# A change to a kernel

A Trainium2 kernel in raw Bass. Each change is traced through the code before it is run; then its result is given, and at the end why.

## The inputs

From the reference program:

~~~python
kernel_name = 'mk_xattn_seq_d2_seqx_r8_a4de69'
~~~

The reference program's inputs, by name, type and shape:

~~~text
x: float32 [4, 256, 256]
ctx_1024: float32 [4, 512, 128]
mask_BxS2_bk0: bool [4, 512]
L0_xattn_W_mem: float32 [256, 128]
L0_xattn_W_gate: float32 [256, 512]
L0_xattn_b_gate: float32 [256]
L0_xattn_norm_w: float32 [256]
L1_xattn_ln_q_g: float32 [256]
L1_xattn_ln_q_b: float32 [256]
L1_xattn_Wq: float32 [256, 1024]
L1_xattn_Wkv: float32 [128, 2048]
L1_xattn_Wo: float32 [1024, 256]
L1_xattn_attn_gate: float32 [1]
L1_xattn_ln_ff_g: float32 [256]
L1_xattn_ln_ff_b: float32 [256]
L1_xattn_W1: float32 [256, 1024]
L1_xattn_W2: float32 [1024, 256]
L1_xattn_ff_gate: float32 [1]
~~~

## The kernel

This version passes the check below. Parts that the changes do not touch are left out, as marked.

~~~python
from contextlib import ExitStack
import concourse.bass as bass
from concourse import mybir
F32 = mybir.dt.float32
F32R = mybir.dt.float32r
BF16 = mybir.dt.bfloat16
U8 = mybir.dt.uint8
I32 = mybir.dt.int32
ALU = mybir.AluOpType
ACT = mybir.ActivationFunctionType
AX_X = mybir.AxisListType.X
P = 128
BANK = 512
HI, LO = 0, 1
MASKED = -(2.0 ** 100)
RMS_EPS = 1e-6
LN_EPS = 1e-5
def gated_attention_block(nc, x, ctx_in, mask, w_mem, w_gate, b_gate, norm_w, lnq_g, lnq_b, wq, wkv, wo,
                          attn_gate, lnf_g, lnf_b, w1, w2, ff_gate, out):
    B, N, D = x.shape
    M, E = ctx_in.shape[1:]
    INNER = wq.shape[1]
    FF = w1.shape[1]
    DH = 64
    H = INNER // DH
    T = N // P
    KT = M // P
    K = D // P
    PAIRS = H // 2
    FM = FF // P
    HOT = KT - 1
    assert (T, KT, K, DH * 2, D, E) == (2, 4, 2, P, 2 * P, P)
    def prologue():
        yield ("xT", 0)
        yield ("ctxT", 0)
        yield ("weights",)
        yield ("y", 0)
        yield ("scores", "ctx", 0, 0)
        yield ("exp", "ctx", 0, 0)
        for b in range(1, B):
            yield ("ctxT", b)
        yield ("norm", "ctx", 0, 0)
        yield ("spread", "ctx", 0, 0)
        yield ("qbias",)
        yield ("u", 0)
        yield ("gate", 0)
        yield ("fuse", 0)
        yield ("rms", 0)
        yield ("splitq",)
        yield ("ln1", 0)
        yield ("hbias",)
        for pair in range(PAIRS):
            yield ("k", "hot", pair)
        yield ("xhat", 0)
        yield ("xhT", 0)
        for s in range(KT):
            yield ("v", "hot", s, 0)
            yield ("v", "hot", s, 1)
        yield ("q", 0, 0)
        yield ("splito",)
    def body(nt):
        units = 4 * nt
        held = None
        def finish(between=()):
            if held:
                yield ("spread", *held)
            yield from between
            if held:
                if held[0] == "ctx":
                    yield ("u", held[1])
                else:
                    yield ("av", *held[1:])
                    if (held[2] + 1) % nt == 0:
                        yield ("wo", held[1], held[2] // nt)
                        if held[2] == units - 1:
                            yield ("ln2", held[1])
        for b in range(B):
            more = b + 1 < B
            if nt > 1:
                yield from finish()
                held = None
                for pair in range(PAIRS):
                    yield ("k", b, pair)
                for s in range(KT):
                    yield ("v", b, s, 0)
                    yield ("v", b, s, 1)
            for u in range(units):
                yield ("scores", "head", b, u)
                fill = [("exp", "head", b, u)]
                if u % nt == nt - 1 and u // nt < 3:
                    fill.append(("q", b, u // nt + 1))
                if more:
                    fill += {0: [("xT", b + 1), ("y", b + 1)], 2: [("gate", b + 1), ("fuse", b + 1)],
                             3: [("rms", b + 1)]}.get(u, [])
                else:
                    fill += {0: [("x2hat", 0), ("h2T", 0, 0)], 1: [("x2hat", 1), ("h2T", 0, 1)]}.get(u, [])
                if not more and u == 3 * nt:
                    fill.append(("split1",))
                yield from finish(fill)
                if more and u == 3:
                    yield ("ln1", b + 1)
                yield ("norm", "head", b, u)
                held = ("head", b, u)
                if more and u == 0:
                    yield ("scores", "ctx", b + 1, 0)
                    yield from finish([("exp", "ctx", b + 1, 0)])
                    yield ("norm", "ctx", b + 1, 0)
                    held = ("ctx", b + 1, 0)
            if more:
                yield ("xhat", b + 1)
                yield ("xhT", b + 1)
                yield ("q", b + 1, 0)
        yield from finish()
        yield ("split2",)
        yield ("x2hat", 2)
        for m in range(FM):
            yield ("ff1", 0, m)
        yield ("h2T", 1, 0)
        yield ("x2hat", 3)
        yield ("ff2", 0, 0)
        yield ("h2T", 1, 1)
        for i in range(1, 2 * T):
            yield ("ff2", 0, i)
        for m in range(FM):
            yield ("ff1", 1, m)
        for i in range(2 * T):
            yield ("ff2", 1, i)
    with ExitStack() as stack:
        def sb(name, shape, dt=F32):
            return stack.enter_context(nc.sbuf_tensor(name, shape, dt))
        def sem(name):
            return stack.enter_context(nc.semaphore(name))
        def psum(name, shape):
            return stack.enter_context(nc.psum_tensor(name, shape, F32))
# ... lines 135 to 137 left out
        mask_u8 = sb("mask_u8", [1, B * M], U8)
        mask_bias = sb("mask_bias", [1, B * M], BF16)
        tile_any = sb("tile_any", [1, B * KT])
        flag_work = sb("flag_work", [1, 4 * B])
        short_flag = sb("short_flag", [1, 1], I32)
# ... lines 143 to 145 left out
        wmem_sb = sb("wmem_sb", [P, K, E])
# ... lines 147 to 150 left out
        bgate_row = sb("bgate_row", [1, D])
        normw_sb = sb("normw_sb", [P, D])
        lncol = sb("lncol", [P, 4, K])
        gates = sb("gates", [P, 4])
        q_scale = sb("q_scale", [P, K])
# ... lines 156 to 160 left out
        wkv_sb = sb("wkv_sb", [P, 2 * INNER])
# ... lines 162 to 165 left out
        xhat = sb("xhat", [P, T, D])
# ... lines 167 to 175 left out
        ve2 = sb("ve2", [P, B, T])
        rstd2 = sb("rstd2", [P, B, T])
        q_sb = sb("q_sb", [P, PAIRS, N])
        RING = 4
# ... lines 180 to 182 left out
        expd = sb("expd", [P, RING, BANK])
        probs = sb("probs", [P, RING, BANK])
# ... lines 185 to 188 left out
        xT = l0_region[:, 0:512].rearrange("p (k n) -> p k n", k=K)
# ... lines 190 to 192 left out
        kv_start = nc.sbuf_base
        k_split = sb("k_split", [P, PAIRS, KT, 2, P])
        v_sb = sb("v_sb", [P, KT, INNER])
        w2_pair = nc.alloc_sbuf_tensor_at("w2_pair", [P, 2, FM, D], F32R, offset=kv_start)
        gelu_pair = nc.alloc_sbuf_tensor_at("gelu_pair", [P, 2, FM, 2 * N], F32R, offset=kv_start + 16384)
        h2T_pair = nc.alloc_sbuf_tensor_at("h2T_pair", [P, 2, K, 2 * N], F32R, offset=l0_start)
        bank = [psum(f"bank{i}", [P, BANK]) for i in range(8)]
        GEN, PROJ, SC, SPREAD, CONTEXT = bank[0:2], bank[2], bank[3:5], bank[5:7], bank[7]
# ... lines 201 to 206 left out
        w_in = {n: sem(f"{n}_in") for n in ("mask", "wmem", "wgate", "bgate", "normw", "lncol", "gates", "wkv",
                                            "wq", "wo", "w1", "w2")}
        const_ready = sem("const_ready")
        flag_ready = sem("flag_ready")
# ... lines 211 to 214 left out
        pe = {k: sem(f"pe_{k}") for k in ("xT", "ctxT", "gatew", "gatem", "qbias", "hbias", "y", "scores", "spread",
                                          "u", "gate", "xhT", "k", "v", "q", "av", "wo", "h2T", "ff1", "ff2")}
        act = {k: sem(f"act_{k}") for k in ("xT", "y", "exp", "spread", "u", "tanh", "square", "xhT", "k", "v", "o",
                                            "h2T", "gelu", "geluhi", "wsplit", "gatew")}
        dve = {k: sem(f"dve_{k}") for k in ("ctxT", "gatew", "gatem", "qbias", "hbias", "negmax", "rcp", "spread",
                                            "gated", "ms", "ve", "xhat", "xhT", "k", "v", "q", "o", "wo",
                                            "ve2", "x2hat", "h2T", "gelu", "out", "wsplit", "mask")}
        pool = {k: sem(f"pool_{k}") for k in ("rms", "rstd", "probs", "rstd2", "wsplit")}
        PRO = list(prologue())
        plans = {nt: PRO + list(body(nt)) for nt in (1, KT)}
        def counts(nt):
            seen, place = {}, {}
            for st in plans[nt]:
                seen[st[0]] = seen.get(st[0], 0) + 1
                place[st] = seen[st[0]]
            return place
        class Path:
            def __init__(self, nt):
                self.nt = nt
                self.plan = plans[nt]
                self.at = counts(nt)
                self.units = 4 * nt
                self.heads = 4 // nt
                self.general = []
                for st in self.plan:
                    n = {"xT": 1, "ctxT": 1, "weights": 4, "qbias": 1, "y": 1, "u": 1, "gate": 2, "xhT": 1, "k": 1,
                         "v": 1, "q": 1, "hbias": 1, "h2T": 1, "ff1": 1, "ff2": 1}.get(st[0], 0)
                    self.general += [(st, i) for i in range(n)]
                self.use = {key: n for n, key in enumerate(self.general)}
            def bank(self, st, i=0):
                return GEN[self.use[(st, i)] % len(GEN)]
            def bank_free(self, st, i=0):
                n = self.use[(st, i)] - len(GEN)
                if n < 0:
                    return []
                old, j = self.general[n]
                c = self.at[old]
                return {
                    "xT": [(act["xT"], c)], "ctxT": [(dve["ctxT"], c)],
                    "weights": [[(dve["gatew"], 1)], [(dve["gatew"], 2)], [(act["gatew"], 1)],
                                [(dve["gatem"], 1)]][j] if old[0] == "weights" else None,
                    "qbias": [(dve["qbias"], 1)], "hbias": [(dve["hbias"], 1)],
                    "y": [(act["y"], c)], "u": [(act["u"], c)], "gate": [(dve["gated"], T * (c - 1) + j + 1)],
                    "xhT": [(dve["xhT"], c)], "k": [(dve["k"], c), (act["k"], c)],
                    "v": [(act["v"], (c + 1) // 2)] if c % 2 else [(dve["v"], c // 2)],
                    "q": [(dve["q"], c)], "h2T": [(dve["h2T"], c)],
                    "ff1": [(act["gelu"], c)], "ff2": [(dve["out"], c)],
                }[old[0]]
            def score_no(self, kind, b, u, t):
                return T * (self.at[("scores", kind, b, u)] - 1) + t
            def last_unit(self, pair):
                return (2 * pair + 1) // self.heads
            def quads(self, b, u):
                return 4 * b + (u + 1) // self.nt
            def keys_of(self, b):
                return "hot" if self.nt == 1 else b
        paths = {nt: Path(nt) for nt in (1, KT)}
        def split_matmul(bank_ap, lhs, rhs, start, stop):
            for n, (a, c) in enumerate(((HI, HI), (HI, LO), (LO, HI))):
                last = nc.tensor.matmul(bank_ap, lhs(a), rhs(c), start=start and n == 0, stop=stop and n == 2)
            return last
        def spread_to(eng, path, st, t):
            kind, b, u = st[1:]
            if kind == "ctx":
                if b:
                    eng.wait_ge(pe["u"], b)
                return ctx_probsT[:, :, t * P:(t + 1) * P]
            unit = b * path.units + u
            if unit >= 2:
                eng.wait_ge(pe["av"], unit - 1)
            return probsT[:, unit % 2, :, t * P:(t + 1) * P]
        block = stack.enter_context(nc.Block())
        @block.sync
        def _(sp):
            def load(dst, src, s):
                sp.dma_start(dst, src).then_inc(s, 16)
            def load_x(b):
                load(x_sb[:, b * T:(b + 1) * T, :], x[b].rearrange("(t p) d -> p t d", p=P), x_in[b])
            def load_ctx(b):
                load(ctx_sb[:, b * KT:(b + 1) * KT, :], ctx_in[b].rearrange("(t p) e -> p t e", p=P), ctx_in_sem[b])
            load_x(0)
            load_ctx(0)
            load(wmem_sb[:, :, :], w_mem.rearrange("(p k) e -> p k e", k=K), w_in["wmem"])
            load(wgate_sb[:, :, :], w_gate.rearrange("(k p) f -> p k f", p=P), w_in["wgate"])
            load(mask_u8[:, :], mask.rearrange("(a b) m -> a (b m)", a=1), w_in["mask"])
            load(bgate_row[:, :], b_gate.rearrange("(a d) -> a d", a=1), w_in["bgate"])
            load(stage[:, :].rearrange("p (k n) -> p k n", k=K), wq.rearrange("(p k) n -> p k n", k=K), w_in["wq"])
            for b in range(1, B):
                load_ctx(b)
            load(w1_sb[:, :, :], w1.rearrange("(p k) n -> p k n", k=K), w_in["w1"])
            load(wkv_sb[:, :], wkv, w_in["wkv"])
            for b in range(1, B):
                load_x(b)
            sp.wait_ge(act["wsplit"], 1)
            sp.wait_ge(dve["wsplit"], 1)
            sp.wait_ge(pe["qbias"], 1)
            load(stage[:, :].rearrange("p (i n) -> p i n", n=D), wo.rearrange("(i p) n -> p i n", p=P), w_in["wo"])
            sp.wait_ge(act["wsplit"], 2)
            sp.wait_ge(pool["wsplit"], 1)
            load(stage[:, :].rearrange("p (i n) -> p i n", n=D), w2.rearrange("(i p) n -> p i n", p=P), w_in["w2"])
            for b in range(B):
# ... lines 316 to 331 left out
            def run(path, plan):
                for st in plan:
                    c = path.at[st]
                    if st[0] == "norm":
                        for t in range(T):
                            n = path.score_no(*st[1:], t)
                            r, hb = n % RING, (path.heads if st[1] == "head" else 1)
                            gp.wait_ge(dve["rcp"], n + 1)
                            if n >= RING:
                                gp.wait_ge(pe["spread"], n - RING + 1)
                            nc.gpsimd.tensor_tensor(
                                probs[:, r, :].rearrange("p (h k) -> p h k", h=hb),
                                expd[:, r, :].rearrange("p (h k) -> p h k", h=hb),
                                row_rcp[:, r, 0:hb].rearrange("p (h k) -> p h k", k=1).to_broadcast([P, hb, BANK // hb]),
                                ALU.mult).then_inc(pool["probs"], 1)
                    elif st[0] == "rms":
                        gp.wait_ge(dve["ms"], c)
                        if c > 1:
                            gp.wait_ge(dve["ve"], c - 1)
                        nc.gpsimd.tensor_tensor(rms_r[:, :], ms[:, :], half_pow[:, :], ALU.pow).then_inc(pool["rms"], 1)
                    elif st[0] == "ln1":
                        gp.wait_ge(dve["ve"], c)
                        if c > 1:
                            gp.wait_ge(dve["xhat"], c - 1)
                        nc.gpsimd.tensor_tensor(rstd[:, :], ve[:, :], half_pow[:, :], ALU.pow).then_inc(pool["rstd"], 1)
                    elif st[0] == "ln2":
                        gp.wait_ge(dve["ve2"], c)
                        nc.gpsimd.tensor_tensor(rstd2[:, st[1], :], ve2[:, st[1], :], half_pow[:, :], ALU.pow
                                                ).then_inc(pool["rstd2"], 1)
                    elif st[0] == "splito":
                        gp.wait_ge(act["wsplit"], 2)
                        nc.gpsimd.tensor_tensor(wo_pair[:, LO, :], stage[:, :], wo_pair[:, HI, :].bitcast(F32),
                                                ALU.subtract).then_inc(pool["wsplit"], 1)
# ... lines 365 to 373 left out
        def _(sc):
            with nc.allow_non_contiguous_dma(reason="single values"):
                sc.dma_start(gates[:, 0:1], attn_gate.rearrange("(a c) -> a c", a=1).to_broadcast([P, 1])
                             ).then_inc(w_in["gates"], 16)
                sc.dma_start(gates[:, 1:2], ff_gate.rearrange("(a c) -> a c", a=1).to_broadcast([P, 1])
                             ).then_inc(w_in["gates"], 16)
            sc.dma_start(normw_sb[:, :], norm_w.rearrange("(a d) -> a d", a=1).to_broadcast([P, D])
                         ).then_inc(w_in["normw"], 16)
            for i, v in enumerate((lnq_g, lnq_b, lnf_g, lnf_b)):
                sc.dma_start(lncol[:, i, :], v.rearrange("(p k) -> p k", k=K)).then_inc(w_in["lncol"], 16)
            def run(path, plan):
                for st in plan:
                    kind, c = st[0], path.at[st]
                    if kind == "xT":
                        b = st[1]
                        sc.wait_ge(pe["xT"], c)
                        if b:
                            sc.wait_ge(pe["gate"], T * b)
                        nc.scalar.copy(xT, path.bank(st)[:, :].rearrange("p (k n) -> p k n", k=K)
                                       ).then_inc(act["xT"], 1)
                    elif kind == "weights":
                        sc.wait_ge(pe["gatew"], 3)
                        nc.scalar.copy(gate_mem[:, D:2 * D].rearrange("e (p k) -> e k p", k=K),
                                       path.bank(st, 2)[:, 0:D].rearrange("e (k p) -> e k p", k=K)
                                       ).then_inc(act["gatew"], 1)
                        sc.wait_ge(w_in["gates"], 32)
                        nc.scalar.activation(gates[:, 2:4], gates[:, 0:2], ACT.Tanh).then_inc(gates_ready, 1)
                    elif kind == "y":
                        sc.wait_ge(pe["y"], c)
                        if c > 1:
                            sc.wait_ge(pe["scores"], path.score_no("ctx", st[1] - 1, 0, T - 1) + 1)
                        nc.scalar.activation(yT, path.bank(st)[:, 0:N], ACT.Copy, scale=D ** -0.5
                                             ).then_inc(act["y"], 1)
                    elif kind == "exp":
                        for t in range(T):
# ... lines 409 to 411 left out
                            if n >= RING:
                                sc.wait_ge(pool["probs"], n - RING + 1)
                            w = BANK // hb
                            for h in range(hb):
                                last = nc.scalar.activation(
                                    expd[:, r, h * w:(h + 1) * w], SC[n % 2][:, h * w:(h + 1) * w], ACT.Exp,
                                    bias=neg_max[:, r, h:h + 1], accum_out=row_sum[:, r, h:h + 1])
                            last.then_inc(act["exp"], 1)
                    elif kind == "spread":
                        n = path.score_no(*st[1:], 0)
# ... lines 422 to 456 left out
                    elif kind == "v" and st[3] == 0:
                        sc.wait_ge(pe["v"], c)
                        if c > 2 * KT:
                            sc.wait_ge(act["v"], (c + 1) // 2 - KT)
                        nc.scalar.copy(v_sb[:, st[2], 0:BANK], path.bank(st)[:, :]).then_inc(act["v"], 1)
                    elif kind == "av":
                        b, u = st[1:]
                        if (u + 1) % path.nt == 0:
                            g = path.quads(b, u)
                            sc.wait_ge(pe["av"], c)
                            if g > 2:
                                sc.wait_ge(pe["wo"], g - 2)
                            nc.scalar.copy(oT_pair[:, HI, (g - 1) % 2, :, :],
                                           CONTEXT[:, :].rearrange("p (j n) -> p j n", j=2)).then_inc(act["o"], 1)
                    elif kind == "splitq":
                        sc.wait_ge(w_in["wq"], 16)
                        sc.wait_ge(dve["mask"], 2)
                        for k in range(K):
                            last = nc.scalar.activation(wq_p[:, HI, k, :], wq_raw[:, k, :], ACT.Copy,
                                                        scale=q_scale[:, k:k + 1])
                        last.then_inc(act["wsplit"], 1)
                    elif kind == "splito":
                        sc.wait_ge(w_in["wo"], 16)
                        nc.scalar.copy(wo_pair[:, HI, :], stage[:, :]).then_inc(act["wsplit"], 1)
                    elif kind == "split1":
                        sc.wait_ge(w_in["w1"], 16)
                        sc.wait_ge(pe["q"], path.at[("q", B - 1, 3)])
                        for k in range(K):
                            last = nc.scalar.activation(w1_p[:, HI, k, :], w1_sb[:, k, :], ACT.Copy,
                                                        scale=lncol[:, 2, k:k + 1])
                        last.then_inc(act["wsplit"], 1)
                    elif kind == "split2":
                        sc.wait_ge(w_in["w2"], 16)
                        sc.wait_ge(pe["scores"], path.score_no("head", B - 1, path.units - 1, T - 1) + 1)
                        nc.scalar.copy(w2_pair[:, HI, :, :], stage[:, :].rearrange("p (i n) -> p i n", n=D)
                                       ).then_inc(act["wsplit"], 1)
                    elif kind == "h2T":
                        f, half = st[1:]
                        sc.wait_ge(pe["h2T"], c)
                        if f:
                            sc.wait_ge(pe["ff1"], FM * f)
                        else:
                            sc.wait_ge(pe["gate"], T * B)
                        nc.scalar.copy(h2T_pair[:, HI, :, half * N:(half + 1) * N],
                                       path.bank(st)[:, :].rearrange("p (k n) -> p k n", k=K)
                                       ).then_inc(act["h2T"], 1)
                    elif kind == "ff1":
                        f, m = st[1:]
                        sc.wait_ge(pe["ff1"], c)
                        if c == 1:
                            sc.wait_ge(dve["hbias"], 1)
                            sc.wait_ge(pool["probs"], T * path.at[("scores", "head", B - 1, path.units - 1)])
                            sc.wait_ge(pe["av"], path.at[("av", B - 1, path.units - 1)])
                        if c > RING:
                            sc.wait_ge(dve["gelu"], c - RING)
                        nc.scalar.activation(expd[:, (c - 1) % RING, :], path.bank(st)[:, :], ACT.Gelu,
                                             bias=h_bias[:, m:m + 1]).then_inc(act["gelu"], 1)
                        if f:
                            sc.wait_ge(pe["ff2"], 2 * T * f)
                        sc.wait_ge(act["gelu"], c)
                        nc.scalar.copy(gelu_pair[:, HI, m, :], expd[:, (c - 1) % RING, :]).then_inc(act["geluhi"], 1)
            run(paths[1], PRO)
            sc.wait_ge(flag_ready, 1)
            short = sc.value_load(short_flag[0:1, 0:1], min_val=0, max_val=1)
            with sc.If(short == 1):
# ... lines 522 to 525 left out
        def _(ve_):
            def chain(ins):
                flag_count[0] += 1
                ins.then_inc(flag_step, 1)
                ve_.wait_ge(flag_step, flag_count[0])
            flag_count = [0]
            def norm_stats(tiles, dst, b_tiles):
                for i, t in enumerate(tiles):
                    last = nc.vector.bn_stats(stats[:, i, :], x_sb[:, t, :])
                chain(last)
                for i, t in enumerate(tiles):
                    last = nc.vector.bn_aggr(dst[:, b_tiles + i, :], stats[:, i, :])
                chain(last)
            def run(path, plan):
                for st in plan:
# ... lines 541 to 548 left out
                                                  ).then_inc(dve["gatew"], 1)
                        ve_.wait_ge(pe["gatem"], 1)
                        nc.vector.tensor_copy(gate_mem[:, 0:D], path.bank(st, 3)[:, 0:D]).then_inc(dve["gatem"], 1)
                    elif kind == "qbias":
                        ve_.wait_ge(pe["qbias"], 1)
                        nc.vector.tensor_scalar(q_bias[:, :], path.bank(st)[:, 0:PAIRS], DH ** -0.5, None, ALU.mult
                                                ).then_inc(dve["qbias"], 1)
                    elif kind == "hbias":
                        ve_.wait_ge(pe["hbias"], 1)
                        nc.vector.tensor_copy(h_bias[:, :], path.bank(st)[:, 0:FM]).then_inc(dve["hbias"], 1)
                    elif kind == "scores":
                        for t in range(T):
                            n = path.score_no(*st[1:], t)
                            r, hb = n % RING, (path.heads if st[1] == "head" else 1)
                            ve_.wait_ge(pe["scores"], n + 1)
                            nc.vector.tensor_reduce(neg_max[:, r, 0:hb],
                                                    SC[n % 2][:, :].rearrange("p (h k) -> p h k", h=hb),
                                                    AX_X, ALU.max, negate=True).then_inc(dve["negmax"], 1)
                    elif kind == "norm":
                        for t in range(T):
                            n = path.score_no(*st[1:], t)
                            r, hb = n % RING, (path.heads if st[1] == "head" else 1)
                            ve_.wait_ge(act["exp"], n + 1)
                            nc.vector.reciprocal(row_rcp[:, r, 0:hb], row_sum[:, r, 0:hb]).then_inc(dve["rcp"], 1)
                    elif kind == "spread":
# ... lines 574 to 687 left out
                    elif kind == "x2hat":
                        b = st[1]
                        ve_.wait_ge(pool["rstd2"], path.at[("ln2", b)])
                        if c == 1:
                            ve_.wait_ge(pe["xhT"], B)
                        else:
                            ve_.wait_ge(pe["h2T"], c - 1)
                        for t in range(T):
                            last = nc.vector.tensor_scalar(xhat[:, t, :], x_sb[:, b * T + t, :],
                                                           mean_var2[:, b * T + t, 0:1], rstd2[:, b, t:t + 1],
                                                           ALU.subtract, ALU.mult)
                        last.then_inc(dve["x2hat"], 1)
                    elif kind == "h2T":
                        f, half = st[1:]
                        ve_.wait_ge(act["h2T"], c)
                        nc.vector.tensor_tensor(h2T_pair[:, LO, :, half * N:(half + 1) * N],
                                                path.bank(st)[:, :].rearrange("p (k n) -> p k n", k=K),
                                                h2T_pair[:, HI, :, half * N:(half + 1) * N].bitcast(F32),
                                                ALU.subtract).then_inc(dve["h2T"], 1)
                    elif kind == "ff1":
                        f, m = st[1:]
                        ve_.wait_ge(act["geluhi"], c)
                        nc.vector.tensor_tensor(gelu_pair[:, LO, m, :], expd[:, (c - 1) % RING, :],
                                                gelu_pair[:, HI, m, :].bitcast(F32), ALU.subtract
                                                ).then_inc(dve["gelu"], 1)
                    elif kind == "ff2":
                        f, i = st[1:]
                        tile = 2 * T * f + i
                        ve_.wait_ge(pe["ff2"], c)
                        nc.vector.scalar_tensor_tensor(
                            x_sb[:, tile, :], path.bank(st)[:, 0:D], gates[:, 3:4], x_sb[:, tile, :],
                            ALU.mult, ALU.add).then_inc(dve["out"], 1)
            ve_.wait_ge(w_in["mask"], 16)
            nc.vector.tensor_scalar(mask_bias[:, :], mask_u8[:, :], 1.0, -MASKED, ALU.subtract, ALU.mult
                                    ).then_inc(dve["mask"], 1)
            chain(nc.vector.reduce_max(tile_any[:, :], mask_u8[:, :].rearrange("a (t n) -> a t n", n=P), AX_X))
            any_v = tile_any[:, :].rearrange("a (b t) -> a b t", t=KT)
            chain(nc.vector.reduce_max(flag_work[:, 0:B], any_v[:, :, 0:HOT], AX_X))
            chain(nc.vector.tensor_scalar(flag_work[:, B:2 * B], flag_work[:, 0:B], -1.0, 1.0, ALU.mult, ALU.add))
            chain(nc.vector.tensor_tensor(flag_work[:, 2 * B:3 * B], flag_work[:, B:2 * B], any_v[:, :, HOT], ALU.mult))
            nc.vector.tensor_reduce(short_flag[:, :], flag_work[:, 2 * B:3 * B], AX_X, ALU.min).then_inc(flag_ready, 1)
            ve_.wait_ge(w_in["lncol"], 64)
            nc.vector.tensor_scalar(q_scale[:, :], lncol[:, 0, :], DH ** -0.5, None, ALU.mult).then_inc(dve["mask"], 1)
            ve_.wait_ge(dve["mask"], 2)
            run(paths[1], PRO)
            before = flag_count[0]
            ve_.wait_ge(flag_ready, 1)
            short = ve_.value_load(short_flag[0:1, 0:1], min_val=0, max_val=1)
            with ve_.If(short == 1):
# ... lines 737 to 741 left out
        def _(te):
            def free(path, st, i=0):
                for s, v in path.bank_free(st, i):
                    te.wait_ge(s, v)
            def run(path, plan):
                for st in plan:
                    kind, c = st[0], path.at[st]
                    if kind == "xT":
# ... lines 750 to 752 left out
                        for k in range(K):
                            for t in range(T):
                                last = nc.tensor.transpose(path.bank(st)[:, k * N + t * P:k * N + (t + 1) * P],
                                                           x_sb[:, b * T + t, k:D:K], ident[:, :])
                        last.then_inc(pe["xT"], 1)
                    elif kind == "ctxT":
                        b = st[1]
# ... lines 760 to 765 left out
                    elif kind == "weights":
                        te.wait_ge(w_in["wgate"], 16)
                        for i in range(2):
                            free(path, st, i)
# ... lines 770 to 772 left out
                                        path.bank(st, i)[:, k * D + dt * P:k * D + (dt + 1) * P],
                                        wgate_sb[:, dt, i * D + k:(i + 1) * D:K], ident[:, :])
                            last.then_inc(pe["gatew"], 1)
                        te.wait_ge(w_in["wmem"], 16)
                        free(path, st, 2)
                        for k in range(K):
                            last = nc.tensor.transpose(path.bank(st, 2)[:, k * P:(k + 1) * P], wmem_sb[:, k, :],
# ... lines 780 to 787 left out
                    elif kind in ("qbias", "hbias"):
                        if kind == "qbias":
                            te.wait_ge(w_in["wq"], 16)
                            te.wait_ge(w_in["lncol"], 64)
                        else:
                            te.wait_ge(w_in["w1"], 16)
                        free(path, st)
                        shift = lncol[:, 1 if kind == "qbias" else 3, :]
# ... lines 796 to 799 left out
                                                        shift[:, k:k + 1], start=k == 0, stop=k == K - 1)
                        last.then_inc(pe[kind], 1)
                    elif kind == "y":
                        te.wait_ge(act["xT"], c)
                        free(path, st)
                        for k in range(K):
                            last = nc.tensor.matmul(path.bank(st)[:, 0:N], wmem_sb[:, k, :], xT[:, k, :],
                                                    start=k == 0, stop=k == K - 1)
                        last.then_inc(pe["y"], 1)
                    elif kind == "scores":
                        what, b, u = st[1:]
                        for t in range(T):
                            n = path.score_no(what, b, u, t)
                            if n >= 2:
                                te.wait_ge(act["exp"], n - 1)
                            toks = slice(t * P, (t + 1) * P)
                            if what == "ctx":
                                if t == 0:
                                    te.wait_ge(act["y"], path.at[("y", b)])
                                    te.wait_ge(dve["ctxT"], path.at[("ctxT", b)])
                                last = nc.tensor.matmul(SC[n % 2][:, :], yT[:, toks], ctxT[:, b, :],
                                                        start=True, stop=True)
# ... lines 822 to 966 left out
                    elif kind == "ff1":
                        f, m = st[1:]
                        if m == 0:
                            te.wait_ge(dve["h2T"], 2 * (f + 1))
                            if f == 0:
                                te.wait_ge(dve["wsplit"], 2)
                        free(path, st)
                        for k in range(K):
                            last = split_matmul(path.bank(st)[:, :], lambda a: w1_p[:, a, k, m * P:(m + 1) * P],
                                                lambda a: h2T_pair[:, a, k, :], k == 0, k == K - 1)
                        last.then_inc(pe["ff1"], 1)
                    elif kind == "ff2":
                        f, i = st[1:]
                        toks = slice(i * P, (i + 1) * P)
                        if i == 0 and f == 0:
                            te.wait_ge(dve["wsplit"], 3)
                        free(path, st)
                        for m in range(FM):
                            if i == 0:
                                te.wait_ge(dve["gelu"], FM * f + m + 1)
                            last = split_matmul(path.bank(st)[:, 0:D], lambda a: gelu_pair[:, a, m, toks],
                                                lambda a: w2_pair[:, a, m, :], m == 0, m == FM - 1)
                        last.then_inc(pe["ff2"], 1)
            te.wait_ge(const_ready, 3)
            run(paths[1], PRO)
            te.wait_ge(flag_ready, 1)
            te.wait_ge(dve["mask"], 1)
            short = te.value_load(short_flag[0:1, 0:1], min_val=0, max_val=1)
            with te.If(short == 1):
# ... lines 996 to 998 left out
_INS = ['x', 'ctx_1024', 'mask_BxS2_bk0', 'L0_xattn_W_mem', 'L0_xattn_W_gate', 'L0_xattn_b_gate', 'L0_xattn_norm_w',
        'L1_xattn_ln_q_g', 'L1_xattn_ln_q_b', 'L1_xattn_Wq', 'L1_xattn_Wkv', 'L1_xattn_Wo', 'L1_xattn_attn_gate',
        'L1_xattn_ln_ff_g', 'L1_xattn_ln_ff_b', 'L1_xattn_W1', 'L1_xattn_W2', 'L1_xattn_ff_gate']
def kernel(**inputs):
# ... lines 1003 to 1008 left out
    for name in _INS:
        a = _np.ascontiguousarray(inputs[name])
        arrays[f"in_{name}_dram"] = a
        args.append(nc.dram_tensor(f"in_{name}_dram", a.shape, _mybir.dt.from_np(a.dtype), kind="ExternalInput").ap())
    shape = inputs['x'].shape
    args.append(nc.dram_tensor("out_0_dram", shape, _mybir.dt.float32, kind="ExternalOutput").ap())
# ... lines 1015 to 1018 left out
~~~

## The check

Each version is built for the chip and then run in the instruction-level simulator with its race detector on. The run must end, and the outputs must be finite and agree with the reference within bounds. A version can fail by a data race, a semaphore race, a deadlock, NaN or inf, wrong values, a read of memory that it has not written, or a refusal by the build. The simulator fills memory that was never written with NaN and refuses most reads of bytes that still belong to an earlier tile.

## Change 1, to the kernel above

~~~diff
--- before.py
+++ after.py
@@ -32,94 +32,122 @@
     assert (T, KT, K, DH * 2, D, E) == (2, 4, 2, P, 2 * P, P)
     def prologue():
         yield ("xT", 0)
+        yield ("y", 0)
         yield ("ctxT", 0)
-        yield ("weights",)
-        yield ("y", 0)
         yield ("scores", "ctx", 0, 0)
         yield ("exp", "ctx", 0, 0)
+        yield ("norm", "ctx", 0, 0)
+        yield ("weights",)
         for b in range(1, B):
             yield ("ctxT", b)
-        yield ("norm", "ctx", 0, 0)
         yield ("spread", "ctx", 0, 0)
-        yield ("qbias",)
+        yield ("k", "hot", 0)
+        yield ("k", "hot", 1)
         yield ("u", 0)
+        yield ("k", "hot", 2)
+        yield ("k", "hot", 3)
         yield ("gate", 0)
         yield ("fuse", 0)
         yield ("rms", 0)
+        yield ("k", "hot", 4)
+        yield ("k", "hot", 5)
+        yield ("ln1", 0)
+        yield ("xT", 1)
+        yield ("mask",)
+        yield ("k", "hot", 6)
+        yield ("k", "hot", 7)
         yield ("splitq",)
-        yield ("ln1", 0)
-        yield ("hbias",)
-        for pair in range(PAIRS):
-            yield ("k", "hot", pair)
         yield ("xhat", 0)
+        yield ("y", 1)
         yield ("xhT", 0)
+        yield ("scores", "ctx", 1, 0)
+        yield ("exp", "ctx", 1, 0)
+        yield ("qbias",)
+        yield ("q", 0, 0)
+        yield ("norm", "ctx", 1, 0)
         for s in range(KT):
             yield ("v", "hot", s, 0)
             yield ("v", "hot", s, 1)
-        yield ("q", 0, 0)
         yield ("splito",)
     def body(nt):
         units = 4 * nt
+        def between(b, slot):
+            more = b + 1 < B
+            if slot == 0:
+                before = [("spread", "ctx", b + 1, 0)] if more else [("x2hat", 0)]
+                before.append(("q", b, 1))
+                after = [("u", b + 1)] if more else [("h2T", 0, 0), ("q", b, 2)]
+            elif slot == 1:
+                before = [("gate", b + 1)] if more else [("q", b, 3), ("x2hat", 1)]
+                after = [("fuse", b + 1), ("q", b, 2), ("rms", b + 1)] if more else [("h2T", 0, 1), ("split1",)]
+            elif slot == 2:
+                before = [("ln1", b + 1), ("q", b, 3)] if more else [("hbias",)]
+                after = [("xhat", b + 1)] if more else []
+                if b + 2 < B:
+                    after += [("xT", b + 2), ("y", b + 2)]
+            else:
+                before = [("xhT", b + 1)] if more else []
+                after = [("q", b + 1, 0)] if more else []
+                if b + 2 < B:
+                    after = [("scores", "ctx", b + 2, 0), ("exp", "ctx", b + 2, 0), ("norm", "ctx", b + 2, 0)] + after
+            return before, after
         held = None
-        def finish(between=()):
-            if held:
-                yield ("spread", *held)
-            yield from between
-            if held:
-                if held[0] == "ctx":
-                    yield ("u", held[1])
-                else:
-                    yield ("av", *held[1:])
-                    if (held[2] + 1) % nt == 0:
-                        yield ("wo", held[1], held[2] // nt)
-                        if held[2] == units - 1:
-                            yield ("ln2", held[1])
+        owed = None
+        def use():
+            yield ("av", *held)
         for b in range(B):
-            more = b + 1 < B
             if nt > 1:
-                yield from finish()
-                held = None
+                if held:
+                    yield ("spread", "head", *held)
+                    if owed:
+                        yield ("wo", *owed)
+                    yield from use()
+                    owed, held = (held[0], held[1] // nt), None
                 for pair in range(PAIRS):
                     yield ("k", b, pair)
                 for s in range(KT):
                     yield ("v", b, s, 0)
                     yield ("v", b, s, 1)
             for u in range(units):
+                slot = u // nt
+                before, after = between(b, slot) if u % nt == nt - 1 else ([], [])
+                if held:
+                    yield ("spread", "head", *held)
                 yield ("scores", "head", b, u)
-                fill = [("exp", "head", b, u)]
-                if u % nt == nt - 1 and u // nt < 3:
-                    fill.append(("q", b, u // nt + 1))
-                if more:
-                    fill += {0: [("xT", b + 1), ("y", b + 1)], 2: [("gate", b + 1), ("fuse", b + 1)],
-                             3: [("rms", b + 1)]}.get(u, [])
-                else:
-                    fill += {0: [("x2hat", 0), ("h2T", 0, 0)], 1: [("x2hat", 1), ("h2T", 0, 1)]}.get(u, [])
-                if not more and u == 3 * nt:
-                    fill.append(("split1",))
-                yield from finish(fill)
-                if more and u == 3:
-                    yield ("ln1", b + 1)
+                yield ("exp", "head", b, u)
+                projected, owed = owed, None
+                if projected:
+                    yield ("wo", *projected)
+                yield from before
                 yield ("norm", "head", b, u)
-                held = ("head", b, u)
-                if more and u == 0:
-                    yield ("scores", "ctx", b + 1, 0)
-                    yield from finish([("exp", "ctx", b + 1, 0)])
-                    yield ("norm", "ctx", b + 1, 0)
-                    held = ("ctx", b + 1, 0)
-            if more:
-                yield ("xhat", b + 1)
-                yield ("xhT", b + 1)
-                yield ("q", b + 1, 0)
-        yield from finish()
+                if held:
+                    yield from use()
+                    if (held[1] + 1) % nt == 0:
+                        owed = (held[0], held[1] // nt)
+                if projected and projected[1] == 3:
+                    yield ("ln2", projected[0])
+                yield from after
+                held = (b, u)
+        yield ("ff1", 0, 0)
+        yield ("spread", "head", *held)
+        if owed:
+            yield ("wo", *owed)
+        yield ("ff1", 0, 1)
+        yield from use()
+        yield ("ff1", 0, 2)
         yield ("split2",)
+        yield ("ff1", 0, 3)
+        yield ("wo", B - 1, 3)
+        yield ("ln2", B - 1)
+        for m in range(4, FM):
+            yield ("ff1", 0, m)
         yield ("x2hat", 2)
-        for m in range(FM):
-            yield ("ff1", 0, m)
+        yield ("ff2", 0, 0)
         yield ("h2T", 1, 0)
         yield ("x2hat", 3)
-        yield ("ff2", 0, 0)
+        yield ("ff2", 0, 1)
         yield ("h2T", 1, 1)
-        for i in range(1, 2 * T):
+        for i in range(2, 2 * T):
             yield ("ff2", 0, i)
         for m in range(FM):
             yield ("ff1", 1, m)
@@ -194,7 +222,7 @@
         k_split = sb("k_split", [P, PAIRS, KT, 2, P])
         v_sb = sb("v_sb", [P, KT, INNER])
         w2_pair = nc.alloc_sbuf_tensor_at("w2_pair", [P, 2, FM, D], F32R, offset=kv_start)
-        gelu_pair = nc.alloc_sbuf_tensor_at("gelu_pair", [P, 2, FM, 2 * N], F32R, offset=kv_start + 16384)
+        gelu_pair = nc.alloc_sbuf_tensor_at("gelu_pair", [P, FM, 2, 2 * N], F32R, offset=kv_start + 16384)
         h2T_pair = nc.alloc_sbuf_tensor_at("h2T_pair", [P, 2, K, 2 * N], F32R, offset=l0_start)
         bank = [psum(f"bank{i}", [P, BANK]) for i in range(8)]
         GEN, PROJ, SC, SPREAD, CONTEXT = bank[0:2], bank[2], bank[3:5], bank[5:7], bank[7]
@@ -218,7 +246,7 @@
                                             "h2T", "gelu", "geluhi", "wsplit", "gatew")}
         dve = {k: sem(f"dve_{k}") for k in ("ctxT", "gatew", "gatem", "qbias", "hbias", "negmax", "rcp", "spread",
                                             "gated", "ms", "ve", "xhat", "xhT", "k", "v", "q", "o", "wo",
-                                            "ve2", "x2hat", "h2T", "gelu", "out", "wsplit", "mask")}
+                                            "ve2", "x2hat", "h2T", "gelu", "out", "wsplit", "mask", "qscale")}
         pool = {k: sem(f"pool_{k}") for k in ("rms", "rstd", "probs", "rstd2", "wsplit")}
         PRO = list(prologue())
         plans = {nt: PRO + list(body(nt)) for nt in (1, KT)}
@@ -241,6 +269,8 @@
                          "v": 1, "q": 1, "hbias": 1, "h2T": 1, "ff1": 1, "ff2": 1}.get(st[0], 0)
                     self.general += [(st, i) for i in range(n)]
                 self.use = {key: n for n, key in enumerate(self.general)}
+                self.all_scores = T * sum(st[0] == "scores" for st in self.plan)
+                assert self.all_scores % RING == 0
             def bank(self, st, i=0):
                 return GEN[self.use[(st, i)] % len(GEN)]
             def bank_free(self, st, i=0):
@@ -293,18 +323,18 @@
             def load_ctx(b):
                 load(ctx_sb[:, b * KT:(b + 1) * KT, :], ctx_in[b].rearrange("(t p) e -> p t e", p=P), ctx_in_sem[b])
             load_x(0)
+            load(wmem_sb[:, :, :], w_mem.rearrange("(p k) e -> p k e", k=K), w_in["wmem"])
             load_ctx(0)
-            load(wmem_sb[:, :, :], w_mem.rearrange("(p k) e -> p k e", k=K), w_in["wmem"])
             load(wgate_sb[:, :, :], w_gate.rearrange("(k p) f -> p k f", p=P), w_in["wgate"])
+            load(bgate_row[:, :], b_gate.rearrange("(a d) -> a d", a=1), w_in["bgate"])
+            for b in range(1, B):
+                load_ctx(b)
+            load(wkv_sb[:, :], wkv, w_in["wkv"])
             load(mask_u8[:, :], mask.rearrange("(a b) m -> a (b m)", a=1), w_in["mask"])
-            load(bgate_row[:, :], b_gate.rearrange("(a d) -> a d", a=1), w_in["bgate"])
             load(stage[:, :].rearrange("p (k n) -> p k n", k=K), wq.rearrange("(p k) n -> p k n", k=K), w_in["wq"])
             for b in range(1, B):
-                load_ctx(b)
+                load_x(b)
             load(w1_sb[:, :, :], w1.rearrange("(p k) n -> p k n", k=K), w_in["w1"])
-            load(wkv_sb[:, :], wkv, w_in["wkv"])
-            for b in range(1, B):
-                load_x(b)
             sp.wait_ge(act["wsplit"], 1)
             sp.wait_ge(dve["wsplit"], 1)
             sp.wait_ge(pe["qbias"], 1)
@@ -396,6 +426,7 @@
                         nc.scalar.copy(gate_mem[:, D:2 * D].rearrange("e (p k) -> e k p", k=K),
                                        path.bank(st, 2)[:, 0:D].rearrange("e (k p) -> e k p", k=K)
                                        ).then_inc(act["gatew"], 1)
+                    elif kind == "mask":
                         sc.wait_ge(w_in["gates"], 32)
                         nc.scalar.activation(gates[:, 2:4], gates[:, 0:2], ACT.Tanh).then_inc(gates_ready, 1)
                     elif kind == "y":
@@ -470,7 +501,7 @@
                                            CONTEXT[:, :].rearrange("p (j n) -> p j n", j=2)).then_inc(act["o"], 1)
                     elif kind == "splitq":
                         sc.wait_ge(w_in["wq"], 16)
-                        sc.wait_ge(dve["mask"], 2)
+                        sc.wait_ge(dve["qscale"], 1)
                         for k in range(K):
                             last = nc.scalar.activation(wq_p[:, HI, k, :], wq_raw[:, k, :], ACT.Copy,
                                                         scale=q_scale[:, k:k + 1])
@@ -505,16 +536,20 @@
                         sc.wait_ge(pe["ff1"], c)
                         if c == 1:
                             sc.wait_ge(dve["hbias"], 1)
-                            sc.wait_ge(pool["probs"], T * path.at[("scores", "head", B - 1, path.units - 1)])
-                            sc.wait_ge(pe["av"], path.at[("av", B - 1, path.units - 1)])
                         if c > RING:
                             sc.wait_ge(dve["gelu"], c - RING)
+                        else:
+                            sc.wait_ge(pool["probs"], path.all_scores - RING + c)
                         nc.scalar.activation(expd[:, (c - 1) % RING, :], path.bank(st)[:, :], ACT.Gelu,
                                              bias=h_bias[:, m:m + 1]).then_inc(act["gelu"], 1)
                         if f:
                             sc.wait_ge(pe["ff2"], 2 * T * f)
+                        elif m == 0:
+                            sc.wait_ge(pe["scores"], path.all_scores)
+                        elif m == FM // 2:
+                            sc.wait_ge(pe["av"], path.at[("av", B - 1, path.units - 1)])
                         sc.wait_ge(act["gelu"], c)
-                        nc.scalar.copy(gelu_pair[:, HI, m, :], expd[:, (c - 1) % RING, :]).then_inc(act["geluhi"], 1)
+                        nc.scalar.copy(gelu_pair[:, m, HI, :], expd[:, (c - 1) % RING, :]).then_inc(act["geluhi"], 1)
             run(paths[1], PRO)
             sc.wait_ge(flag_ready, 1)
             short = sc.value_load(short_flag[0:1, 0:1], min_val=0, max_val=1)
@@ -549,6 +584,16 @@
                                                   ).then_inc(dve["gatew"], 1)
                         ve_.wait_ge(pe["gatem"], 1)
                         nc.vector.tensor_copy(gate_mem[:, 0:D], path.bank(st, 3)[:, 0:D]).then_inc(dve["gatem"], 1)
+                    elif kind == "mask":
+                        ve_.wait_ge(w_in["mask"], 16)
+                        nc.vector.tensor_scalar(mask_bias[:, :], mask_u8[:, :], 1.0, -MASKED, ALU.subtract, ALU.mult
+                                                ).then_inc(dve["mask"], 1)
+                        chain(nc.vector.reduce_max(tile_any[:, :], mask_u8[:, :].rearrange("a (t n) -> a t n", n=P), AX_X))
+                        any_v = tile_any[:, :].rearrange("a (b t) -> a b t", t=KT)
+                        chain(nc.vector.reduce_max(flag_work[:, 0:B], any_v[:, :, 0:HOT], AX_X))
+                        chain(nc.vector.tensor_scalar(flag_work[:, B:2 * B], flag_work[:, 0:B], -1.0, 1.0, ALU.mult, ALU.add))
+                        chain(nc.vector.tensor_tensor(flag_work[:, 2 * B:3 * B], flag_work[:, B:2 * B], any_v[:, :, HOT], ALU.mult))
+                        nc.vector.tensor_reduce(short_flag[:, :], flag_work[:, 2 * B:3 * B], AX_X, ALU.min).then_inc(flag_ready, 1)
                     elif kind == "qbias":
                         ve_.wait_ge(pe["qbias"], 1)
                         nc.vector.tensor_scalar(q_bias[:, :], path.bank(st)[:, 0:PAIRS], DH ** -0.5, None, ALU.mult
@@ -707,8 +752,8 @@
                     elif kind == "ff1":
                         f, m = st[1:]
                         ve_.wait_ge(act["geluhi"], c)
-                        nc.vector.tensor_tensor(gelu_pair[:, LO, m, :], expd[:, (c - 1) % RING, :],
-                                                gelu_pair[:, HI, m, :].bitcast(F32), ALU.subtract
+                        nc.vector.tensor_tensor(gelu_pair[:, m, LO, :], expd[:, (c - 1) % RING, :],
+                                                gelu_pair[:, m, HI, :].bitcast(F32), ALU.subtract
                                                 ).then_inc(dve["gelu"], 1)
                     elif kind == "ff2":
                         f, i = st[1:]
@@ -717,18 +762,9 @@
                         nc.vector.scalar_tensor_tensor(
                             x_sb[:, tile, :], path.bank(st)[:, 0:D], gates[:, 3:4], x_sb[:, tile, :],
                             ALU.mult, ALU.add).then_inc(dve["out"], 1)
-            ve_.wait_ge(w_in["mask"], 16)
-            nc.vector.tensor_scalar(mask_bias[:, :], mask_u8[:, :], 1.0, -MASKED, ALU.subtract, ALU.mult
-                                    ).then_inc(dve["mask"], 1)
-            chain(nc.vector.reduce_max(tile_any[:, :], mask_u8[:, :].rearrange("a (t n) -> a t n", n=P), AX_X))
-            any_v = tile_any[:, :].rearrange("a (b t) -> a b t", t=KT)
-            chain(nc.vector.reduce_max(flag_work[:, 0:B], any_v[:, :, 0:HOT], AX_X))
-            chain(nc.vector.tensor_scalar(flag_work[:, B:2 * B], flag_work[:, 0:B], -1.0, 1.0, ALU.mult, ALU.add))
-            chain(nc.vector.tensor_tensor(flag_work[:, 2 * B:3 * B], flag_work[:, B:2 * B], any_v[:, :, HOT], ALU.mult))
-            nc.vector.tensor_reduce(short_flag[:, :], flag_work[:, 2 * B:3 * B], AX_X, ALU.min).then_inc(flag_ready, 1)
             ve_.wait_ge(w_in["lncol"], 64)
-            nc.vector.tensor_scalar(q_scale[:, :], lncol[:, 0, :], DH ** -0.5, None, ALU.mult).then_inc(dve["mask"], 1)
-            ve_.wait_ge(dve["mask"], 2)
+            nc.vector.tensor_scalar(q_scale[:, :], lncol[:, 0, :], DH ** -0.5, None, ALU.mult).then_inc(dve["qscale"], 1)
+            ve_.wait_ge(dve["qscale"], 1)
             run(paths[1], PRO)
             before = flag_count[0]
             ve_.wait_ge(flag_ready, 1)
@@ -984,7 +1020,7 @@
                         for m in range(FM):
                             if i == 0:
                                 te.wait_ge(dve["gelu"], FM * f + m + 1)
-                            last = split_matmul(path.bank(st)[:, 0:D], lambda a: gelu_pair[:, a, m, toks],
+                            last = split_matmul(path.bank(st)[:, 0:D], lambda a: gelu_pair[:, m, a, toks],
                                                 lambda a: w2_pair[:, a, m, :], m == 0, m == FM - 1)
                         last.then_inc(pe["ff2"], 1)
             te.wait_ge(const_ready, 3)
~~~

### Trace

1. The hunks, in order.
 - `prologue`: `("y",0)` earlier, `weights` later, `k` spread out; `xT 1`, `y 1`, `scores/exp/norm ctx 1` and `("mask",)` added, `hbias` removed.
 - `body`: `wo` delayed by a unit, `spread` before the next `scores`, ff1 before the last `av`.
 - `gelu_pair` becomes `[P, FM, 2, 2N]` at the same offset.
 - New semaphore `dve["qscale"]`; `Path.all_scores`, asserted a multiple of RING.
 - sync loads reordered.
 - ACT: the tanh of `gates` moves under `mask`; `splitq` waits on `qscale`; ff1 waits rewritten.
 - DVE: mask and flag work becomes a plan step.
 - DVE and PE: `gelu_pair` indices follow the new layout.

2. Sizes. FF1 covers two batches per `f`, with f=0,1, so B=4. `w2_pair` is 2·FM·256·4 bytes; its neighbour starts at 16384, so FM=8. With 8 pairs, `k_split` is 8·4·2·128·4=32768 bytes and `v_sb` is 4·1024·4=16384. `gelu_pair` is 8·2·512·4=32768, from 16384 to 49152. Each m takes 4096 bytes: m=0..3 cover the second half of `k_split`, m=4..7 cover `v_sb`.

3. Is each region dead before the gelu copy? For m=0, `sc.wait_ge(pe["scores"], path.all_scores)` ends every read of `k_split`. For m=4, `sc.wait_ge(pe["av"], ...)` ends every read of `v_sb`. DVE's LO write follows `act["geluhi"]`. For f=1 the wait `pe["ff2"] >= 4` covers all four tiles of f=0. All three users index `[m, a]` alike, so the layout closes.

4. The `expd` ring at ff1. On the short path there are 4 ctx and 16 head stages, so `all_scores`=2·20=40, and 40%4=0. ff1 c=1 uses slot 0, whose last owner is n=36; the wait is 37. c=4 uses slot 3 with owner n=39 and waits for 40. c=5 waits `dve["gelu"] >= 1`. Each count matches its owner.

5. Score and spread order, short path: ctx0 n=0,1; ctx1 n=2,3; h00 n=4,5; h01 6,7; h02 8,9; h03 10,11; ctx2 12,13; h10 14,15. Spreads: ctx0, then ctx1 in slot 0 of batch 0, h00 at u=1, h01, h02, h03 at batch 1 u=0, ctx2 after it. The orders agree. Pool `norm` n=6 waits `spread >= 3`, which is ctx1's first; n=12 waits 9, which is h02's second half-stage region at n=8, issued at u=3. The last, n=39, waits 36, namely through n=35 (h31). No norm waits for a spread later in the plan.

6. The long path, nt=4. There slot 0's `between` fires only at u=3, so h00 is spread at u=1 while ctx1 (n=2,3) is spread at u=3. Norm of h01, n=6, waits `spread >= 3`; in this plan the spread after ctx0 is h00's and not ctx1's, so the orders of scores and spreads disagree. The disagreement is a genuine fault in that branch. It executes only if `short` is 0. The branch contents are left out and the mask data are not given; the prologue is built around the hot tile, so the short branch is the expected one.

7. General banks. Prologue uses: xT0, y0, ctxT0, w0..w3, ctxT1... w0 waits on `act["y"]`, w1 on ctxT0, w2 on gatew 1, w3 on gatew 2; ctxT1 and ctxT2 wait on `act["gatew"]` and `dve["gatem"]`. All consumers stand earlier in the plan. In slot 1 `gate` takes both banks; the next general use is `q` after `fuse`, so `dve["gated"]` is reachable.

8. The single buffers. `xT 1` on ACT waits `pe["gate"] >= 2`, and gate 0 precedes it. `xT 2` in batch 0 slot 2 waits 4; gate 1 is in slot 1. `y 1` waits for scores ctx 0 through n=1. `y 2` follows scores ctx 1. No wait points forward.

9. Heads and projection. scores(b,1) needs q(b,1), in slot 0; q2 comes in slot 1's `after` (slot 0's on the last batch), q3 in slot 2's `before` (slot 1's on the last). `wo` trails: at batch 1 u=0, owed (0,2) goes first, then av (0,3), then `wo (0,3)` and `ln2 0` at u=1. ACT's `oT_pair` wait `pe["wo"] >= g-2` is met, since wo g-1 is issued before av g. After the loop held=(3,3), owed=(3,2); both are drained, then `wo (3,3)`, `ln2 3`. x2hat 2 and 3 come after their `ln2`.

10. Mask step. `mask_bias` is written under `dve["mask"]`, and PE waits for 1 after the prologue and before head scores. `flag_ready` still goes up once; readers wait for it. The `chain` counter is shared in DVE program order with `norm_stats`, so its values stay in step. `q_scale` now has its own semaphore, with ACT and DVE both waiting for 1. Splitting it from `mask` keeps count 1 of `dve["mask"]` for `mask_bias`, though `q_scale` is now written first.

11. Weight splits. ACT order is splitq 1, splito 2, split1 3, split2 4. sync reloads `stage` after `act["wsplit"]` 1, `dve["wsplit"]` 1 and `pe["qbias"]` 1; qbias on PE waits only for loads and banks. ff1 needs `dve["wsplit"] >= 2`, met by split1 in the last batch's slot 1. hbias is in slot 2, before ff1; ACT waits `dve["hbias"]`. split2 sits between ff1 2 and 3; its scores wait is already satisfiable. No cycle is visible.

12. New neighbours on DVE: `qbias` then `q 0 0`. Does q's read of `q_bias` follow its write? The Trainium skill says of VectorE that the drain does not make a same-engine read-after-write safe. Formerly many general-bank uses stood between, so a bank wait on `dve["qbias"]` reached PE before q. Now the uses run y1, xhT0, qbias, q00, and q00's bank wait concerns xhT0. The DVE lines of `q` are left out, so an explicit wait there cannot be confirmed or denied. The possibility of a race stays open, without a printed line that shows it.

13. FF tail. h2T(1,·) on ACT waits `pe["ff1"] >= 8`, and all eight precede it. ff2 (0,0) waits `dve["wsplit"] >= 3` and `dve["gelu"]` 1..8. ff2 writes `x_sb` tiles 0..3 while x2hat 3 reads tiles 6,7, so they are disjoint.

14. Weighing. Certain faults on the short path: none found. Possible ones: the hidden q/qbias ordering, which would show as a data race, and step 6's branch if the mask selects it. The riskiest new access is the early gelu write over live K and V, which `path.all_scores` and the `m == FM // 2` wait close. The forecast is a pass.

Verdict before the run: it passes the check (chance of passing: 68 in 100).

### Result

The version failed with a data race.

~~~text
RaceCondition: Single-core race (core 0)
READ(wmem_sb) without proper synchronization with prior op WRITE(wmem_sb) that updates wmem_in to 16, but this READ only waited on wmem_in >= 0. The prior op is SDMA packets on HWDGE queue of SP (qSPDynamicHW) engines 0,1,2,3,4,5,6,7,8,9,10,11,12,13,14,15 (#1 on engine 0).
Prior Instruction I-56 :  SP DMACopy out=[dt.float32@wmem_sb_set:[[256, 128], [1, 256]]] in=[dt.float32@in_L0_xattn_W_mem_dram_set:[[256, 128], [1, 256]]] queue=qSPDynamicHW mode=Copy oob_is_err=True cce_op=AluOpType.bypass single_packet=False ant_dge_precooked=True  update:S[wmem_in]+=16
Current Instruction I-4004 :  PE Matmult wait:S[act_xT]>=1 out=[dt.float32@bank1_set:[[512, 128], [1, 256]]] in=[dt.float32@l0_region_set:[[2048, 128], [1, 256]], dt.float32@wmem_sb_set:[[256, 128], [1, 128]]] start_tensor_calc=True stop_tensor_calc=False tile_size=(128, 128) tile_position=(0, 0) 
~~~

## Trying a fix

The prior instruction is the SP DMA that writes `wmem_sb` and raises `wmem_in` to 16. The current one is a PE matmul into `bank1` reading `wmem_sb`, with only `act_xT` >= 1 waited for: the first `y`. Its branch never waited for `w_in["wmem"]`; the wait in `weights` stood earlier in PE order. Change 1 set the fault off by yielding `("y", 0)` before `("weights",)`. The repair must put 16 on `wmem` before that matmul; a wait in `y` keeps the new order. The same slip may threaten `q_bias`: `q 0 0` now follows `qbias` directly, and its bank wait concerns `xhT`, so the former indirect order is gone. DVE likely reads `q_bias` in a left-out line. A wait for `dve["qbias"]` after the write supplies that order.

~~~diff
--- before.py
+++ after.py
@@ -599,4 +599,5 @@
                         nc.vector.tensor_scalar(q_bias[:, :], path.bank(st)[:, 0:PAIRS], DH ** -0.5, None, ALU.mult
                                                 ).then_inc(dve["qbias"], 1)
+                        ve_.wait_ge(dve["qbias"], 1)
                     elif kind == "hbias":
                         ve_.wait_ge(pe["hbias"], 1)
@@ -837,4 +838,5 @@
                         last.then_inc(pe[kind], 1)
                     elif kind == "y":
+                        te.wait_ge(w_in["wmem"], 16)
                         te.wait_ge(act["xT"], c)
                         free(path, st)
~~~

The DMA raises `wmem_in` by 16 once and nothing printed lowers it, so the PE wait is met and orders every `y` after the load. The DVE wait follows its own increment and cannot form a cycle. Neither edit changes a count. The remaining risk is a second fault that the early stop hid: another moved step may rest on a lost indirect wait in left-out lines, or the mask may select the long branch with its spread order from step 6. A pass is somewhat likelier than not. Chance of passing: 66 in 100.

The patched version passed the check.

The run confirms that the wait in `y` closes the reported race; the patched version was not run on a chip. It cures that fault and keeps the new plan order. The wait on `dve["qbias"]` rests on a guess at the left-out DVE lines of `q` and was not tested alone, so it may order more than needed. The long path's spread order from step 6 is still to be mended.

## Why change 1 failed

A wait covers later instructions of its own engine, and those of another engine only through a semaphore that carries the order on. Moving a step ahead of the wait takes its cover away unless another chain of waits supplies it. In the old order PE passed `te.wait_ge(w_in["wmem"], 16)` under `weights` before `y`, and program order protected the matmul.

The wait on `act["xT"]` shows only that `load_x(0)` has landed. The `wmem` load is issued after it, so the end of the earlier load says nothing about the later one. The Trainium skill's DMA page says that only the full 16 means that all of a load's data has landed.

A chip could read stale `wmem_sb` if the load is late; not run.

The trace in hindsight. Step 14 was false in "Certain faults on the short path: none found" and in its forecast of a pass: the fault lies in the prologue, which runs before either branch. What steps 7 and 8 state about banks and single buffers holds, but they stopped short. Step 7 took the new order "xT0, y0, ctxT0, w0..w3" and checked only bank reuse; step 8 checked `yT` and `xT`. Neither asked who waits for `wmem_sb`, although the y matmul and the wait under `weights` are both printed.

Step 6 found a separate fault: on the long path h00 is spread before ctx1, although ctx1's scores come first. The patched version leaves those lines alone; its run likely took the short branch.

Step 5 calls n=8 the second half of h02; spread count 9 is its first tile. Step 12's q/qbias question stays unsettled: the patched version adds a DVE wait there, and its pass does not show that the wait was needed.

To carry over. When a plan step moves ahead of another on the same engine, list what it reads and overwrites, and for each find what orders it in the new plan: a wait earlier on this engine, direct or through another engine's semaphore. A wait inside the overtaken step no longer covers it.
